# A change to a kernel

A Trainium2 kernel in Tile. Each change is traced through the code before it is run; then its result is given, and at the end why.

## The inputs

From the reference program:

~~~python
kernel_name = 'mk_seq_preln_d2_jaxref_r8_551a5b'
~~~

The reference program's inputs, by name, type and shape:

~~~text
L0_attn_x: float32 [4, 512, 128]
L0_attn_norm_m_w: float32 [128]
L0_attn_in_proj_w: float32 [512, 128]
L0_attn_conv_w: float32 [256, 1, 4]
L0_attn_conv_b: float32 [256]
L0_attn_x_proj_w: float32 [33, 256]
L0_attn_dt_w: float32 [256, 1]
L0_attn_dt_b: float32 [256]
L0_attn_A_log: float32 [256, 16]
L0_attn_D_skip: float32 [256]
L0_attn_out_proj_w: float32 [128, 256]
L0_attn_norm_attn_w: float32 [128]
L0_attn_q_w: float32 [128, 128]
L0_attn_k_w: float32 [64, 128]
L0_attn_v_w: float32 [64, 128]
L0_attn_o_w: float32 [128, 128]
L0_attn_norm_ffn_w: float32 [128]
L0_attn_gate_w: float32 [341, 128]
L0_attn_up_w: float32 [341, 128]
L0_attn_down_w: float32 [128, 341]
L0_ffn_W_fc: float32 [512, 128]
L0_ffn_ln_w: float32 [512]
L0_ffn_ln_b: float32 [512]
L0_ffn_W_proj: float32 [128, 512]
L1_attn_W_in: float32 [128, 512]
L1_attn_conv_w: float32 [4, 1, 256]
L1_attn_conv_b: float32 [256]
L1_attn_W_x: float32 [256, 96]
L1_attn_W_dt: float32 [64, 256]
L1_attn_b_dt: float32 [256]
L1_attn_A_log: float32 [256, 16]
L1_attn_D: float32 [256]
L1_attn_W_out: float32 [256, 128]
L1_ffn_router_w: float32 [128, 8]
L1_ffn_router_b: float32 [8]
L1_ffn_w1: float32 [8, 128, 1024]
L1_ffn_w2: float32 [8, 512, 128]
~~~

## The kernel

This version passes the check below.

~~~python
from contextlib import ExitStack
import concourse.bass as bass
import concourse.tile as tile
from concourse import mybir
from concourse._compat import with_exitstack
from concourse.masks import make_causal_mask, make_identity
F32 = mybir.dt.float32
I32 = mybir.dt.int32
BF16 = mybir.dt.bfloat16
U32 = mybir.dt.uint32
AF = mybir.ActivationFunctionType
ALU = mybir.AluOpType
AX = mybir.AxisListType
PSUM = bass.MemoryType.PSUM
DRAM = bass.MemoryType.DRAM
P = 128
B, T, D = 4, 512, 128
NT = T // P
INNER, NB = 256, 2
NS, KC = 16, 4
DTR1 = 64
HEADS, HD = 4, 32
FFN = 341
FCH = [(0, 128), (128, 128), (256, 85)]
HID, NHC = 512, 4
E, EF = 8, 512
NX = NT + E - 1
WX = 2 * EF + (EF // P) * D
NG = 2
SCALE = HD ** -0.5
NEG = -1e30
_WIDTHS = [
    ("norm_m", 1), ("norm_a", 1), ("norm_f", 1),
    ("cb0", NB), ("db0", NB), ("al0", NB * NS), ("ds0", NB),
    ("lnw", NHC), ("lnb", NHC),
    ("cb1", NB), ("db1", NB), ("al1", NB * NS), ("ds1", NB),
]
COLS, _at = {}, 0
for _n, _w in _WIDTHS:
    COLS[_n] = (_at, _w)
    _at += _w
NV = _at
class Net:
    def __init__(self, ctx, tc, a, out):
        self.tc, self.nc, self.a, self.out = tc, tc.nc, a, out
        pool = lambda name, bufs, **k: ctx.enter_context(tc.tile_pool(name=name, bufs=bufs, **k))
        self.const = pool("const", 1)
        self.tok = pool("tok", 2)
        self.feat = pool("feat", 2)
        self.scan = pool("scan", 2)
        self.small = pool("small", 2)
        self.p_mm = pool("p_mm", 3, space=PSUM)
        self.p_b = pool("p_b", 2, space=PSUM)
        self.p_y = pool("p_y", 1, space=PSUM)
        self.dram = pool("dram", 2, space=DRAM)
        self.x = [None] * B
    def c(self, name, shape, dtype=F32):
        return self.const.tile(shape, dtype, tag=name, name=name)
    def t4(self, name, bufs=None):
        return self.tok.tile([P, NT, D], F32, tag=name, name=name, bufs=bufs)
    def ft(self, name, shape, bufs=None, tag=None):
        return self.feat.tile(shape, F32, tag=tag or name, name=name, bufs=bufs)
    def big(self, name, shape):
        return self.ft(name, shape, tag="big")
    def mm(self, name):
        return self.p_mm.tile([P, T], F32, tag="mm", name=name)
    def mm4(self, name):
        return self.p_mm.tile([P, NT, D], F32, tag="mm", name=name)
    def sm(self, name, shape, bufs=None):
        return self.small.tile(shape, F32, tag=name, name=name, bufs=bufs)
    def vec(self, name):
        at, w = COLS[name]
        return self.vecs[:, at:at + w]
    def load(self, name, shape, view=None):
        t = self.c(f"w_{name}", shape)
        self.nc.sync.dma_start(out=t, in_=self.a[name] if view is None else view)
        return t
    def rows(self, name, chunks):
        w = self.a[name].shape[1]
        return self.load(name, [P, chunks, w], self.a[name].rearrange("(c p) n -> p c n", p=P))
    def setup(self):
        nc = self.nc
        self.load_x(0)
        self.vecs = self.load("vecs", [P, NV])
        self.taps, self.wz, self.step, self.wbc, self.neg_a = [], [], [], [], []
        self.projections(0, "in_proj_t", 1)
        self.ident = self.c("ident", [P, P])
        make_identity(nc, self.ident)
        self.causal = self.c("causal", [P, P])
        make_causal_mask(nc, self.causal, mask_val=NEG)
        self.nhalf = self.c("nhalf", [P, NT])
        nc.gpsimd.memset(self.nhalf, -0.5)
        self.ones = self.c("ones", [P, P])
        nc.gpsimd.memset(self.ones, 1.0)
        self.index = self.c("index", [P, NT, E])
        nc.gpsimd.iota(
            self.index, pattern=[[0, NT], [1, E]], base=-E, channel_multiplier=0,
            allow_small_or_imprecise_dtypes=True,
        )
        for layer in range(2):
            ex = self.c(f"expa{layer}", [P, NB * NS])
            nc.scalar.activation(ex, self.vec(f"al{layer}"), AF.Exp)
            na = self.c(f"nega{layer}", [P, NB * NS])
            nc.vector.tensor_scalar(na, ex, -1.0, None, ALU.mult)
            self.neg_a.append(na)
        pick = self.c("pick", [96, NS])
        nc.vector.tensor_tensor(pick, self.ident[:96, 0:NS], self.ident[:96, 32:32 + NS], ALU.add)
        nc.vector.tensor_tensor(pick, pick, self.ident[:96, 64:64 + NS], ALU.add)
        self.sel = self.c("sel", [96, NS, P], BF16)
        nc.vector.tensor_copy(self.sel, pick.unsqueeze(2).to_broadcast([96, NS, P]))
        self.xpad = []
        for k in range(2):
            t = self.c(f"xpad{k}", [P, KC - 1 + T])
            nc.gpsimd.memset(t[:, 0:KC - 1], 0.0)
            self.xpad.append(t)
        self.decay = []
        for k in range(3):
            t = self.c(f"decay{k}", [P, NG, T])
            nc.gpsimd.memset(t[:, :, 0:1], 0.0)
            self.decay.append(t)
        self.wout0 = self.rows("out_proj_t", NB)
        for b in range(1, B):
            self.load_x(b)
        self.wq = self.load("q_t", [D, D])
        self.wk = self.c("w_k_rep", [D, HEADS, HD])
        kt = self.a["k_t"]
        for h in range(HEADS):
            g = h // 2
            nc.sync.dma_start(out=self.wk[:, h, :], in_=kt[:, g * HD:(g + 1) * HD])
        self.wv = self.load("v_t", [D, 2 * HD])
        self.wo = self.load("o_t", [D, D])
        self.wg = self.load("gate_t", [D, FFN])
        self.wu = self.load("up_t", [D, FFN])
        self.wd = self.c("w_down", [P, len(FCH), D])
        for i, (f0, fn) in enumerate(FCH):
            nc.sync.dma_start(out=self.wd[:fn, i, :], in_=self.a["down_t"][f0:f0 + fn, :])
        raw = self.big("raw_fc", [D, HID])
        nc.sync.dma_start(out=raw, in_=self.a["fc_t"])
        self.wfc = self.ternary("fc", raw, [D, HID])
        raw = self.big("raw_pr", [P, NHC, D])
        nc.sync.dma_start(out=raw, in_=self.a["proj_t"].rearrange("(c p) n -> p c n", p=P))
        self.wpr = self.ternary("pr", raw, [P, NHC, D])
        self.projections(1, "win1", DTR1)
        self.wout1 = self.rows("wout1", NB)
        self.wr = self.load("router_w", [D, E])
        self.br = self.load("router_b", [P, E], self.a["router_b"].partition_broadcast(P))
        self.before = self.c("before", [P, P], BF16)
        nc.gpsimd.memset(self.before, 1.0)
        nc.gpsimd.affine_select(
            out=self.before, in_=self.before, pattern=[[1, P]], compare_op=ALU.is_gt,
            fill=0.0, base=0, channel_multiplier=-1,
        )
        self.ones_b = self.c("ones_b", [P, P], BF16)
        nc.gpsimd.memset(self.ones_b, 1.0)
        self.steps_k = self.c("steps_k", [P, E, NT])
        nc.gpsimd.iota(
            self.steps_k, pattern=[[0, E], [P, NT]], base=0, channel_multiplier=0,
            allow_small_or_imprecise_dtypes=True,
        )
        self.slot = self.c("slot", [P, NX, E])
        nc.gpsimd.iota(
            self.slot, pattern=[[1, NX], [0, E]], base=0, channel_multiplier=0,
            allow_small_or_imprecise_dtypes=True,
        )
        zero = self.big("zero", [P, NX, D])
        nc.gpsimd.memset(zero, 0.0)
        self.sorted = []
        for k in range(2):
            d = self.dram.tile([NX * P, D], F32, tag=f"sorted{k}", name=f"sorted{k}", bufs=1)
            nc.sync.dma_start(out=d.rearrange("(j p) d -> p j d", p=P), in_=zero)
            self.sorted.append(d)
    def projections(self, layer, win, dtr):
        nc = self.nc
        self.wz.append(self.load(f"z{layer}", [D, INNER], self.a[win][:, INNER:]))
        wx = self.ft("raw_in", [D, INNER], tag="pr", bufs=4)
        nc.sync.dma_start(out=wx, in_=self.a[win][:, :INNER])
        row = self.big("raw_cw", [P, KC, INNER])
        nc.sync.dma_start(
            out=row.rearrange("p k n -> p (k n)"), in_=self.a["cw_rows"][layer].partition_broadcast(P)
        )
        w = self.c(f"taps{layer}", [P, KC, INNER])
        nc.vector.tensor_tensor(w, row, wx.unsqueeze(1).to_broadcast([P, KC, INNER]), ALU.mult)
        self.taps.append(w)
        bc = self.ft("raw_bc", [P, NB, 2 * NS], tag="qT", bufs=1)
        nc.sync.dma_start(out=bc, in_=self.a[f"bc{layer}"].rearrange("(c p) n -> p c n", p=P))
        w = self.c(f"wbc{layer}", [P, NB, P])
        nc.gpsimd.memset(w, 0.0)
        for k in range(3):
            nc.gpsimd.tensor_copy(w[:, :, 32 * k:32 * k + NS], bc[:, :, 0:NS])
        nc.gpsimd.tensor_copy(w[:, :, 96:96 + NS], bc[:, :, NS:2 * NS])
        self.wbc.append(w)
        down = self.ft("raw_down", [DTR1, INNER], tag="pr", bufs=4)
        up = self.ft("raw_up", [DTR1, INNER], tag="pr", bufs=4)
        nc.sync.dma_start(out=down[:dtr], in_=self.a[f"down{layer}"])
        nc.sync.dma_start(out=up[:dtr], in_=self.a[f"up{layer}"])
        ps = self.mm("step_ps").rearrange("p (c n) -> p c n", c=NB)
        for c in range(NB):
            nc.tensor.matmul(
                ps[:, c, :], lhsT=down[:dtr, c * P:(c + 1) * P], rhs=up[:dtr], start=True, stop=True
            )
        w = self.c(f"step{layer}", [P, NB, INNER])
        nc.scalar.copy(w, ps)
        self.step.append(w)
    def ternary(self, name, raw, shape):
        nc = self.nc
        col = self.c(f"abs_{name}", [P, 1])
        nc.vector.tensor_reduce(
            col, raw, AX.X if len(shape) == 2 else AX.XY, ALU.add, apply_absolute_value=True
        )
        ps = self.mm(f"abs_ps_{name}")
        nc.tensor.matmul(ps[:, 0:1], lhsT=self.ones, rhs=col, start=True, stop=True)
        thr = self.c(f"thr_{name}", [P, 1])
        nc.vector.tensor_scalar(thr, ps[:, 0:1], 0.5 / (D * HID), 0.5e-6, ALU.mult, ALU.add)
        nthr = self.c(f"nthr_{name}", [P, 1])
        nc.vector.tensor_scalar(nthr, thr, -1.0, None, ALU.mult)
        low = self.big(f"low_{name}", shape)
        nc.vector.tensor_scalar(low, raw, nthr, None, ALU.is_lt)
        w = self.c(f"tern_{name}", shape)
        nc.vector.scalar_tensor_tensor(w, raw, thr, low, ALU.is_gt, ALU.subtract)
        return w
    def load_x(self, b):
        self.x[b] = self.tok.tile([P, NT, D], F32, tag="x", name=f"x_{b}", bufs=B)
        self.nc.sync.dma_start(out=self.x[b], in_=self.a["x"][b].rearrange("(t p) d -> p t d", p=P))
    def rstd(self, name, var, eps):
        nc = self.nc
        ve = self.sm("ve", [P, NT], bufs=4)
        nc.gpsimd.tensor_scalar(ve, var, eps, None, ALU.add)
        r = self.sm("r", [P, NT], bufs=4)
        nc.gpsimd.tensor_tensor(r, ve, self.nhalf, ALU.pow)
        return r
    def moments(self, name, parts):
        nc = self.nc
        mv = self.sm("mv", [P, NT, 2], bufs=4)
        for t, part in enumerate(parts):
            st = self.sm("st", [P, 6], bufs=4)
            nc.vector.bn_stats(st, part)
            nc.vector.bn_aggr(mv[:, t, :], st)
        return mv
    def layernorm(self, name, x):
        nc = self.nc
        mv = self.moments(name, [x[:, t, :] for t in range(NT)])
        r = self.rstd(name, mv[:, :, 1], 1e-5)
        y = self.t4("h", bufs=3) if name == "in" else self.t4("ln")
        for t in range(NT):
            nc.vector.tensor_scalar(
                y[:, t, :], x[:, t, :], mv[:, t, 0:1], r[:, t:t + 1], ALU.subtract, ALU.mult
            )
        return y
    def rmsnorm(self, name, x):
        nc = self.nc
        ss = self.sm("ss", [P, NT], bufs=4)
        y = self.t4("ln")
        for t in range(NT):
            nc.scalar.activation(y[:, t, :], x[:, t, :], AF.Square, scale=D ** -0.5, accum_out=ss[:, t:t + 1])
        r = self.rstd(name, ss, 1e-6)
        for t in range(NT):
            nc.vector.tensor_scalar(y[:, t, :], x[:, t, :], r[:, t:t + 1], None, ALU.mult)
        return y
    def transposed(self, x, scale=None, to=None):
        nc = self.nc
        ps = self.mm("tp")
        for t in range(NT):
            nc.tensor.transpose(ps[:, t * P:(t + 1) * P], x[:, t, :], self.ident)
        y = self.ft("xT", [P, T]) if to is None else to
        if scale is None:
            nc.scalar.copy(y, ps)
        else:
            nc.scalar.activation(y, ps, AF.Identity, scale=scale)
        return y
    def front(self, b, layer, x, scale=None):
        nc = self.nc
        cb, db = (self.vec(f"{n}{layer}") for n in ("cb", "db"))
        taps, wz, step = self.taps[layer], self.wz[layer], self.step[layer]
        self.fronts += 1
        xpad = self.xpad[self.fronts % 2]
        xT = self.transposed(x, scale, to=xpad[:, KC - 1:])
        yield
        xs = self.ft("xs", [P, NB, T])
        for c in range(NB):
            ps = self.mm("conv_ps")
            for k in range(KC):
                nc.tensor.matmul(
                    ps, lhsT=taps[:, k, c * P:(c + 1) * P], rhs=xpad[:, k:k + T],
                    start=(k == 0), stop=(k == KC - 1),
                )
            nc.scalar.activation(xs[:, c, :], ps, AF.Silu, bias=cb[:, c:c + 1])
            yield
        sz = self.ft("sz", [P, NB, T])
        for c in range(NB):
            ps = self.mm("z_ps")
            nc.tensor.matmul(
                ps, lhsT=wz[:, c * P:(c + 1) * P], rhs=xT, start=True, stop=True
            )
            nc.scalar.activation(sz[:, c, :], ps, AF.Silu)
        yield
        ps = self.mm("bc_ps")
        for c in range(NB):
            nc.tensor.matmul(
                ps, lhsT=self.wbc[layer][:, c, :], rhs=xs[:, c, :], start=(c == 0), stop=(c == NB - 1)
            )
        crow = self.ft("crow", [P, T], tag="f", bufs=5)
        nc.scalar.copy(crow[96:96 + NS, :], ps[96:96 + NS, :])
        cd = self.dram.tile([NS, T], F32, tag="cd", name="cd")
        nc.sync.dma_start(out=cd, in_=crow[96:96 + NS, :])
        parts = self.feat.tile([96, T], BF16, tag="parts", name="parts")
        rest = self.ft("rest", [96, T], tag="f", bufs=5)
        nc.scalar.copy(parts, ps[0:96, :])
        for lo, hi in ((32, 64), (64, 96)):
            nc.vector.tensor_tensor(rest[lo:hi, :], ps[lo:hi, :], parts[lo:hi, :], ALU.subtract)
            nc.vector.tensor_copy(parts[lo:hi, :], rest[lo:hi, :])
        nc.vector.tensor_tensor(parts[64:96, :], rest[64:96, :], parts[64:96, :], ALU.subtract)
        yield
        delta = self.ft("delta", [P, NB, T])
        du = self.ft("du", [P, NB, T])
        half = []
        for c in range(NB):
            v, e = self.ft("sp_v", [P, T], tag="f", bufs=5), self.ft("sp_e", [P, T], tag="f", bufs=5)
            ps = self.mm("dl_ps")
            for i in range(NB):
                nc.tensor.matmul(
                    ps, lhsT=step[:, i, c * P:(c + 1) * P], rhs=xs[:, i, :],
                    start=(i == 0), stop=(i == NB - 1),
                )
            nc.scalar.activation(v, ps, AF.Identity, bias=db[:, c:c + 1])
            nc.scalar.activation(e, ps, AF.Abs, bias=db[:, c:c + 1])
            half.append((v, e))
        yield
        for c, (v, e) in enumerate(half):
            nc.scalar.activation(e, e, AF.Exp, scale=-1.0)
        for c, (v, e) in enumerate(half):
            ln = self.ft("sp_l", [P, T], tag="f", bufs=5)
            nc.scalar.activation(ln, e, AF.Ln, bias=1.0)
            nc.vector.scalar_tensor_tensor(v, v, 0.0, e, ALU.max, ALU.add)
            nc.gpsimd.tensor_tensor(ln, ln, e, ALU.subtract)
            nc.vector.scalar_tensor_tensor(e, e, -0.5, e, ALU.mult, ALU.mult)
            nc.vector.scalar_tensor_tensor(ln, ln, 0.0, e, ALU.min, ALU.max)
            nc.gpsimd.tensor_tensor(delta[:, c, :], v, ln, ALU.add)
            nc.gpsimd.tensor_tensor(du[:, c, :], delta[:, c, :], xs[:, c, :], ALU.mult)
            yield
        self.m[b] = xs, sz, delta, du, parts, cd
    def scan_states(self, b, layer):
        nc = self.nc
        xs, sz, delta, du, parts, cd = self.m[b]
        ds, neg_a = self.vec(f"ds{layer}"), self.neg_a[layer]
        jobs = [(c, n) for c in range(NB) for n in range(0, NS, NG)]
        fed = {}
        def feed(k):
            c, n = jobs[k]
            b_n = self.p_b.tile([P, NG, T], F32, tag="b_n", name="b_n")
            for i in range(NG):
                nc.tensor.matmul(b_n[:, i, :], lhsT=self.sel[:, n + i, :], rhs=parts, start=True, stop=True)
            da = self.decay[k % 3]
            for i in range(NG):
                nc.scalar.activation(
                    da[:, i, 1:], delta[:, c, 1:], AF.Exp,
                    scale=neg_a[:, c * NS + n + i:c * NS + n + i + 1],
                )
            rep = self.scan.tile([P, NG, T], F32, tag="rep", name="rep", bufs=3)
            nc.sync.dma_start(
                out=rep.rearrange("p n t -> p (n t)"),
                in_=cd[n:n + NG, :].rearrange("n t -> (n t)").partition_broadcast(P),
            )
            fed[k] = b_n, da, rep
        def drain(k):
            c, n = jobs[k]
            if n == 0:
                y[c] = self.p_y.tile([P, T], F32, tag="y", name="y")
            hs = done[k]
            for i in range(NG):
                nc.tensor.matmul(
                    y[c], lhsT=self.ident, rhs=hs[:, i, :],
                    start=(n + i == 0), stop=(n + i == NS - 1),
                )
            if n + NG == NS:
                nc.vector.scalar_tensor_tensor(
                    xs[:, c, :], xs[:, c, :], ds[:, c:c + 1], y[c], ALU.mult, ALU.add
                )
        y, done = {}, {}
        feed(0)
        for k, (c, n) in enumerate(jobs):
            if k + 1 < len(jobs):
                feed(k + 1)
            b_n, da, rep = fed.pop(k)
            nc.vector.tensor_tensor(
                b_n, b_n, du[:, c, :].unsqueeze(1).to_broadcast([P, NG, T]), ALU.mult
            )
            hs = self.scan.tile([P, NG, T], F32, tag="hs", name="hs", bufs=4)
            nc.vector.tensor_tensor_scan(
                hs.rearrange("p n t -> p (n t)"), da.rearrange("p n t -> p (n t)"),
                b_n.rearrange("p n t -> p (n t)"), 0.0, ALU.mult, ALU.add,
            )
            nc.gpsimd.tensor_tensor(hs, hs, rep, ALU.mult)
            done[k] = hs
            if k >= 2:
                drain(k - 2)
            yield
        drain(len(jobs) - 2)
        drain(len(jobs) - 1)
    def back(self, b, layer):
        nc = self.nc
        xs, sz = self.m[b][:2]
        wout = self.wout0 if layer == 0 else self.wout1
        nc.gpsimd.tensor_tensor(xs, xs, sz, ALU.mult)
        po = self.mm4("out_ps")
        for t in range(NT):
            for c in range(NB):
                nc.tensor.matmul(
                    po[:, t, :], lhsT=xs[:, c, t * P:(t + 1) * P], rhs=wout[:, c, :],
                    start=(c == 0), stop=(c == NB - 1),
                )
        return po
    def front0(self, b):
        self.h[b] = self.layernorm("in", self.x[b])
        x = self.rmsnorm("m", self.h[b])
        yield
        yield from self.front(b, 0, x, self.vec("norm_m"))
    def scan0(self, b):
        yield from self.scan_states(b, 0)
    def back0(self, b):
        h = self.h[b]
        self.nc.vector.tensor_tensor(h, h, self.back(b, 0), ALU.add)
    def attention(self, b):
        nc = self.nc
        h = self.h[b]
        xT = self.transposed(self.rmsnorm("a", h), self.vec("norm_a"))
        qT = self.ft("qT", [P, T], bufs=1)
        ps = self.mm("q_ps")
        nc.tensor.matmul(ps, lhsT=self.wq, rhs=xT, start=True, stop=True)
        nc.scalar.mul(qT, ps, SCALE)
        kT = self.ft("kT", [P, T], bufs=1)
        ps = self.mm("k_ps")
        nc.tensor.matmul(ps, lhsT=self.wk.rearrange("p h d -> p (h d)"), rhs=xT, start=True, stop=True)
        nc.scalar.copy(kT, ps)
        v = self.ft("v", [P, NT, 2 * HD], bufs=1)
        ps = self.mm4("v_ps")
        for t in range(NT):
            nc.tensor.matmul(
                ps[:, t, :2 * HD], lhsT=xT[:, t * P:(t + 1) * P], rhs=self.wv, start=True, stop=True
            )
        nc.scalar.copy(v, ps[:, :, :2 * HD])
        yield
        oT = self.ft("oT", [P, T], bufs=1)
        for hd in range(HEADS):
            hp = slice(hd * HD, (hd + 1) * HD)
            probs = []
            for i in range(NT):
                nk = (i + 1) * P
                ps = self.mm("s_ps")
                nc.tensor.matmul(
                    ps[:, :nk], lhsT=qT[hp, i * P:nk], rhs=kT[hp, :nk], start=True, stop=True
                )
                nc.vector.tensor_tensor(ps[:, i * P:nk], ps[:, i * P:nk], self.causal, ALU.add)
                nm = self.sm("nm", [P, 1], bufs=4)
                nc.vector.tensor_reduce(nm, ps[:, :nk], AX.X, ALU.max, negate=True)
                pr = self.ft("pr", [P, T], bufs=4)
                s = self.sm("s", [P, 1], bufs=4)
                nc.scalar.activation(pr[:, :nk], ps[:, :nk], AF.Exp, bias=nm, accum_out=s)
                rs = self.sm("rs", [P, 1], bufs=4)
                nc.vector.reciprocal(rs, s)
                nc.vector.tensor_scalar(pr[:, :nk], pr[:, :nk], rs, None, ALU.mult)
                probs.append(pr)
                yield
            po = self.mm("o_ps")
            for j in range(NT):
                w = (NT - j) * P
                tp = self.mm("tp")
                for i in range(j, NT):
                    nc.tensor.transpose(
                        tp[:, (i - j) * P:(i - j + 1) * P], probs[i][:, j * P:(j + 1) * P], self.ident
                    )
                pT = self.ft("pT", [P, T])
                nc.scalar.copy(pT[:, :w], tp[:, :w])
                g = hd // 2
                nc.tensor.matmul(
                    po[hp, j * P:], lhsT=v[:, j, g * HD:(g + 1) * HD], rhs=pT[:, :w],
                    start=(j == 0), stop=(j == NT - 1),
                )
                yield
            nc.scalar.copy(oT[hp, :], po[hp, :])
        ps = self.mm4("oproj_ps")
        for t in range(NT):
            nc.tensor.matmul(
                ps[:, t, :], lhsT=oT[:, t * P:(t + 1) * P], rhs=self.wo, start=True, stop=True
            )
        nc.vector.tensor_tensor(h, h, ps, ALU.add)
        xT = self.transposed(self.rmsnorm("f", h), self.vec("norm_f"))
        hT = self.big("hT", [P, len(FCH), T])
        for i, (f0, fn) in enumerate(FCH):
            pg = self.mm("gate_ps")
            nc.tensor.matmul(pg[:fn, :], lhsT=self.wg[:, f0:f0 + fn], rhs=xT, start=True, stop=True)
            pu = self.mm("up_ps")
            nc.tensor.matmul(pu[:fn, :], lhsT=self.wu[:, f0:f0 + fn], rhs=xT, start=True, stop=True)
            sg = self.ft("sg", [P, T], tag="sa", bufs=3)
            nc.scalar.activation(sg[:fn, :], pg[:fn, :], AF.Silu)
            nc.vector.tensor_tensor(hT[:fn, i, :], sg[:fn, :], pu[:fn, :], ALU.mult)
        yield
        ps = self.mm4("down_ps")
        for t in range(NT):
            for i, (f0, fn) in enumerate(FCH):
                nc.tensor.matmul(
                    ps[:, t, :], lhsT=hT[:fn, i, t * P:(t + 1) * P], rhs=self.wd[:fn, i, :],
                    start=(i == 0), stop=(i == len(FCH) - 1),
                )
        nc.vector.tensor_tensor(h, h, ps, ALU.add)
        nc.gpsimd.tensor_tensor(self.x[b], self.x[b], h, ALU.add)
        yield
    def bitffn(self, b):
        nc = self.nc
        xT = self.transposed(self.layernorm("b", self.x[b]))
        g = self.big("gelu", [P, NT, HID])
        for t in range(NT):
            ps = self.mm("fc_ps")
            nc.tensor.matmul(ps, lhsT=xT[:, t * P:(t + 1) * P], rhs=self.wfc, start=True, stop=True)
            nc.scalar.activation(g[:, t, :], ps, AF.Gelu)
        yield
        mv = self.moments("h", [g[:, t, :] for t in range(NT)])
        r = self.rstd("h", mv[:, :, 1], 1e-5)
        for t in range(NT):
            nc.vector.tensor_scalar(
                g[:, t, :], g[:, t, :], mv[:, t, 0:1], r[:, t:t + 1], ALU.subtract, ALU.mult
            )
        gT = self.big("geluT", [P, NHC, T])
        lw, lb = self.vec("lnw"), self.vec("lnb")
        for c in range(NHC):
            tp = self.mm("tp")
            for t in range(NT):
                nc.tensor.transpose(tp[:, t * P:(t + 1) * P], g[:, t, c * P:(c + 1) * P], self.ident)
            nc.scalar.activation(
                gT[:, c, :], tp, AF.Identity, scale=lw[:, c:c + 1], bias=lb[:, c:c + 1]
            )
            yield
        ps = self.mm4("proj_ps")
        for t in range(NT):
            for c in range(NHC):
                nc.tensor.matmul(
                    ps[:, t, :], lhsT=gT[:, c, t * P:(t + 1) * P], rhs=self.wpr[:, c, :],
                    start=(c == 0), stop=(c == NHC - 1),
                )
        nc.vector.tensor_tensor(self.x[b], self.x[b], ps, ALU.add)
    def front1(self, b):
        x = self.layernorm("s", self.x[b])
        yield
        yield from self.front(b, 1, x)
    def scan1(self, b):
        yield from self.scan_states(b, 1)
    def back1(self, b):
        self.nc.vector.tensor_tensor(self.x[b], self.x[b], self.back(b, 1), ALU.add)
    def experts(self, b):
        nc = self.nc
        ln = self.layernorm("e", self.x[b])
        xT = self.transposed(ln)
        ps = self.mm4("router_ps")
        for t in range(NT):
            nc.tensor.matmul(
                ps[:, t, :E], lhsT=xT[:, t * P:(t + 1) * P], rhs=self.wr, start=True, stop=True
            )
        lg = self.sm("lg", [P, NT, E])
        nc.vector.tensor_tensor(lg, ps[:, :, :E], self.br.unsqueeze(1).to_broadcast([P, NT, E]), ALU.add)
        mx = self.sm("mx", [P, NT])
        nc.vector.tensor_reduce(mx, lg, AX.X, ALU.max)
        mxb = mx.unsqueeze(2).to_broadcast([P, NT, E])
        first = self.sm("first", [P, NT, E])
        nc.vector.tensor_tensor(first, lg, mxb, ALU.is_equal)
        nc.vector.tensor_tensor(first, first, self.index, ALU.mult)
        at = self.sm("at", [P, NT])
        nc.vector.tensor_reduce(at, first, AX.X, ALU.min)
        hot = self.sm("hot", [P, NT, E])
        nc.vector.tensor_tensor(hot, self.index, at.unsqueeze(2).to_broadcast([P, NT, E]), ALU.is_equal)
        nc.vector.tensor_tensor(lg, lg, mxb, ALU.subtract)
        nc.scalar.activation(lg, lg, AF.Exp)
        sum_e = self.sm("sum_e", [P, NT])
        nc.vector.tensor_reduce(sum_e, lg, AX.X, ALU.add)
        top = self.sm("top", [P, NT])
        nc.vector.reciprocal(top, sum_e)
        hb = self.small.tile([P, NT, E], BF16, tag="hot_b", name="hot_b")
        nc.vector.tensor_copy(hb, hot)
        rk = self.mm("rank_ps")[:, :NT * E].rearrange("p (t e) -> p t e", e=E)
        nc.tensor.matmul(rk, lhsT=self.before, rhs=hb, start=True, stop=False)
        for s in range(1, NT):
            nc.tensor.matmul(
                rk[:, s:, :], lhsT=self.ones_b, rhs=hb[:, :NT - s, :], start=False, stop=(s == NT - 1)
            )
        ct = self.mm("count_ps")[:, :E]
        for t in range(NT):
            nc.tensor.matmul(ct, lhsT=self.ones_b, rhs=hb[:, t, :], start=(t == 0), stop=(t == NT - 1))
        over = self.sm("over", [P, E, NT])
        nc.vector.tensor_tensor(over, ct.unsqueeze(2).to_broadcast([P, E, NT]), self.steps_k, ALU.is_gt)
        tiles = self.sm("tiles", [P, E])
        nc.vector.tensor_reduce(tiles, over, AX.X, ALU.add)
        end = self.sm("end", [P, E])
        nc.vector.tensor_tensor_scan(end, self.ones[:, :E], tiles, 0.0, ALU.mult, ALU.add)
        base = self.sm("base", [P, E])
        nc.vector.tensor_tensor(base, end, tiles, ALU.subtract)
        nc.vector.tensor_scalar(base, base, float(P), None, ALU.mult)
        at = self.sm("slot_of", [P, NT, E])
        nc.vector.tensor_tensor(at, base.unsqueeze(1).to_broadcast([P, NT, E]), rk, ALU.add)
        nc.vector.tensor_tensor(at, at, hot, ALU.mult)
        pos = self.sm("pos", [P, NT])
        nc.vector.tensor_reduce(pos, at, AX.X, ALU.add)
        posi = self.small.tile([P, NT], I32, tag="pos_i", name="pos_i")
        nc.vector.tensor_copy(posi, pos)
        past = self.sm("past", [P, NX, E])
        nc.vector.tensor_tensor(past, end.unsqueeze(1).to_broadcast([P, NX, E]), self.slot, ALU.is_le)
        own = self.sm("own", [P, NX])
        nc.vector.tensor_reduce(own, past, AX.X, ALU.add)
        nc.vector.tensor_scalar(own, own, float(E - 1), None, ALU.min)
        owni = self.small.tile([P, NX], I32, tag="own_i", name="own_i")
        nc.vector.tensor_copy(owni, own)
        srt = self.sorted[b % 2]
        for t in range(NT):
            nc.gpsimd.indirect_dma_start(
                out=srt, out_offset=bass.IndirectOffsetOnAxis(ap=posi[:, t:t + 1].bitcast(U32), axis=0),
                in_=ln[:, t, :], in_offset=None,
            )
        yield
        xg = self.big("xg", [P, NX, D])
        nc.sync.dma_start(out=xg, in_=srt.rearrange("(j p) d -> p j d", p=P))
        back = self.dram.tile([NX * P, D], F32, tag="back", name="back")
        for j in range(NX):
            e = nc.sync.value_load(owni[0:1, j:j + 1], min_val=0, max_val=E - 1)
            w = self.ft("w_x", [P, WX])
            nc.sync.dma_start(out=w, in_=self.a["wx_rows"][bass.ds(e, 1)].rearrange("o p n -> (o p) n"))
            tp = self.mm("tp")
            nc.tensor.transpose(tp[:, :P], xg[:, j, :], self.ident)
            xj = self.ft("xj", [P, P])
            nc.scalar.copy(xj, tp[:, :P])
            pa, pg = self.mm4("a_ps"), self.mm4("g_ps")
            for f in range(EF // P):
                nc.tensor.matmul(
                    pa[:, f, :], lhsT=w[:, f * P:(f + 1) * P], rhs=xj, start=True, stop=True
                )
            for f in range(EF // P):
                nc.tensor.matmul(
                    pg[:, f, :], lhsT=w[:, EF + f * P:EF + (f + 1) * P], rhs=xj, start=True, stop=True
                )
            sa = self.ft("sa", [P, EF // P, P], bufs=3)
            nc.scalar.activation(sa, pa, AF.Silu)
            nc.vector.tensor_tensor(sa, sa, pg, ALU.mult)
            ps = self.mm("w2_ps")
            for f in range(EF // P):
                nc.tensor.matmul(
                    ps[:, :D], lhsT=sa[:, f, :], rhs=w[:, 2 * EF + f * D:2 * EF + (f + 1) * D],
                    start=(f == 0), stop=(f == EF // P - 1),
                )
            yj = self.ft("yj", [P, D])
            nc.scalar.copy(yj, ps[:, :D])
            nc.sync.dma_start(out=back[j * P:(j + 1) * P, :], in_=yj)
            yield
        acc = self.t4("acc", bufs=1)
        for t in range(NT):
            nc.gpsimd.indirect_dma_start(
                out=acc[:, t, :], out_offset=None, in_=back,
                in_offset=bass.IndirectOffsetOnAxis(ap=posi[:, t:t + 1].bitcast(U32), axis=0),
            )
        nc.gpsimd.tensor_tensor(acc, acc, top.unsqueeze(2).to_broadcast([P, NT, D]), ALU.mult)
        nc.gpsimd.tensor_tensor(acc, acc, self.x[b], ALU.add)
        self.store(b, acc)
    def store(self, b, t):
        self.nc.sync.dma_start(out=self.out[b].rearrange("(t p) d -> p t d", p=P), in_=t)
    def dense(self, b):
        yield from self.attention(b)
        yield from self.bitffn(b)
    def run(self):
        self.h, self.m, self.fronts = [None] * B, [None] * B, 0
        self.setup()
        for _ in self.front0(0):
            pass
        order = [(0, 0), (0, 1), (0, 2), (1, 0), (0, 3), (1, 1), (1, 2), (1, 3)]
        scans, fronts = (self.scan0, self.scan1), (self.front0, self.front1)
        backs, after = (self.back0, self.back1), (self.dense, self.experts)
        for i, (layer, b) in enumerate(order):
            stages = [scans[layer](b)]
            if i > 0:
                l, r = order[i - 1]
                backs[l](r)
                stages.append(after[l](r))
            if i + 1 < len(order):
                l, r = order[i + 1]
                stages.append(fronts[l](r))
            together(*stages)
        self.back1(order[-1][1])
        together(self.experts(order[-1][1]))
def steps(g):
    return {"scan0": 17, "scan1": 17, "front0": 9, "front1": 9, "dense": 39, "experts": 13}[g.__name__]
def together(*stages):
    stages = [g for g in stages if g is not None]
    done = [0] * len(stages)
    while stages:
        i = min(range(len(stages)), key=lambda i: (done[i] + 0.5) / steps(stages[i]))
        done[i] += 1
        if next(stages[i], stages) is stages:
            del stages[i], done[i]
@with_exitstack
def tile_net(ctx: ExitStack, tc: tile.TileContext, a, out):
    Net(ctx, tc, a, out).run()
def _layout(i):
    import numpy as np
    g = {k: np.asarray(v) for k, v in i.items()}
    l0, f0, l1, f1 = "L0_attn_", "L0_ffn_", "L1_attn_", "L1_ffn_"
    def col(v):
        v = v.reshape(-1, P, *v.shape[1:])
        return np.swapaxes(v, 0, 1).reshape(P, -1)
    vecs = {
        "norm_m": col(g[l0 + "norm_m_w"]), "norm_a": col(g[l0 + "norm_attn_w"]),
        "norm_f": col(g[l0 + "norm_ffn_w"]),
        "cb0": col(g[l0 + "conv_b"]), "db0": col(g[l0 + "dt_b"]), "al0": col(g[l0 + "A_log"]),
        "ds0": col(g[l0 + "D_skip"]), "lnw": col(g[f0 + "ln_w"]), "lnb": col(g[f0 + "ln_b"]),
        "cb1": col(g[l1 + "conv_b"]),
        "db1": col(g[l1 + "b_dt"]), "al1": col(g[l1 + "A_log"]), "ds1": col(g[l1 + "D"]),
    }
    a = {
        "x": g[l0 + "x"],
        "vecs": np.concatenate([vecs[n] for n, _ in _WIDTHS], axis=1),
        "in_proj_t": g[l0 + "in_proj_w"].T, "bc0": g[l0 + "x_proj_w"][:2 * NS].T,
        "down0": g[l0 + "x_proj_w"][2 * NS:], "up0": g[l0 + "dt_w"].T, "out_proj_t": g[l0 + "out_proj_w"].T,
        "q_t": g[l0 + "q_w"].T, "k_t": g[l0 + "k_w"].T, "v_t": g[l0 + "v_w"].T,
        "o_t": g[l0 + "o_w"].T, "gate_t": g[l0 + "gate_w"].T, "up_t": g[l0 + "up_w"].T,
        "down_t": g[l0 + "down_w"].T, "fc_t": g[f0 + "W_fc"].T, "proj_t": g[f0 + "W_proj"].T,
        "win1": g[l1 + "W_in"], "bc1": g[l1 + "W_x"][:, DTR1:],
        "down1": g[l1 + "W_x"][:, :DTR1].T, "up1": g[l1 + "W_dt"],
        "wout1": g[l1 + "W_out"], "router_w": g[f1 + "router_w"], "router_b": g[f1 + "router_b"],
        "cw_rows": np.stack([g[l0 + "conv_w"][:, 0, :].T.reshape(-1), g[l1 + "conv_w"].reshape(-1)]),
        "wx_rows": np.concatenate(
            [g[f1 + "w1"], g[f1 + "w2"].reshape(E, EF // P, P, D).swapaxes(1, 2).reshape(E, P, -1)], axis=2
        ),
    }
    return {k: np.ascontiguousarray(v) for k, v in a.items()}
def kernel(**inputs):
    import concourse.bacc as bacc
    from concourse.bass_utils import run_bass_kernel_spmd
    nc = bacc.Bacc("TRN2", target_bir_lowering=False, num_devices=1)
    arrays = {f"in_{k}": v for k, v in _layout(inputs).items()}
    a = {
        k[3:]: nc.dram_tensor(k, v.shape, mybir.dt.from_np(v.dtype), kind="ExternalInput").ap()
        for k, v in arrays.items()
    }
    out = nc.dram_tensor("out", (B, T, D), F32, kind="ExternalOutput").ap()
    with tile.TileContext(nc) as tc:
        tile_net(tc, a, out)
    r = run_bass_kernel_spmd(nc, [arrays], core_ids=[0])
    return r.results[0]["out"]
~~~

## The check

Each version is built for the chip and then run in the instruction-level simulator with its race detector on. The run must end, and the outputs must be finite and agree with the reference within bounds. A version can fail by a data race, a semaphore race, a deadlock, NaN or inf, wrong values, a read of memory that it has not written, or a refusal by the build. The simulator fills memory that was never written with NaN and refuses most reads of bytes that still belong to an earlier tile. Tile gives a tile its slot at its first write; tiles of one tag take their slots in the order in which the code first writes them, while other ready work may be reordered; a deadlock over slots is found when the kernel is built.

## Change 1, to the kernel above

~~~diff
--- before.py
+++ after.py
@@ -98,10 +98,9 @@
             allow_small_or_imprecise_dtypes=True,
         )
         for layer in range(2):
-            ex = self.c(f"expa{layer}", [P, NB * NS])
-            nc.scalar.activation(ex, self.vec(f"al{layer}"), AF.Exp)
             na = self.c(f"nega{layer}", [P, NB * NS])
-            nc.vector.tensor_scalar(na, ex, -1.0, None, ALU.mult)
+            nc.scalar.activation(na, self.vec(f"al{layer}"), AF.Exp)
+            nc.vector.tensor_scalar(na, na, -1.0, None, ALU.mult)
             self.neg_a.append(na)
         pick = self.c("pick", [96, NS])
         nc.vector.tensor_tensor(pick, self.ident[:96, 0:NS], self.ident[:96, 32:32 + NS], ALU.add)
@@ -240,7 +239,7 @@
         nc = self.nc
         mv = self.moments(name, [x[:, t, :] for t in range(NT)])
         r = self.rstd(name, mv[:, :, 1], 1e-5)
-        y = self.t4("h", bufs=3) if name == "in" else self.t4("ln")
+        y = self.t4("h", bufs=4) if name == "in" else self.t4("ln")
         for t in range(NT):
             nc.vector.tensor_scalar(
                 y[:, t, :], x[:, t, :], mv[:, t, 0:1], r[:, t:t + 1], ALU.subtract, ALU.mult
@@ -490,7 +489,7 @@
             nc.tensor.matmul(pg[:fn, :], lhsT=self.wg[:, f0:f0 + fn], rhs=xT, start=True, stop=True)
             pu = self.mm("up_ps")
             nc.tensor.matmul(pu[:fn, :], lhsT=self.wu[:, f0:f0 + fn], rhs=xT, start=True, stop=True)
-            sg = self.ft("sg", [P, T], tag="sa", bufs=3)
+            sg = self.ft("sg", [P, T], tag="sa", bufs=2)
             nc.scalar.activation(sg[:fn, :], pg[:fn, :], AF.Silu)
             nc.vector.tensor_tensor(hT[:fn, i, :], sg[:fn, :], pu[:fn, :], ALU.mult)
         yield
@@ -613,29 +612,19 @@
                 in_=ln[:, t, :], in_offset=None,
             )
         yield
-        xg = self.big("xg", [P, NX, D])
-        nc.sync.dma_start(out=xg, in_=srt.rearrange("(j p) d -> p j d", p=P))
         back = self.dram.tile([NX * P, D], F32, tag="back", name="back")
-        for j in range(NX):
+        def load(j):
+            xg = self.ft("xg", [P, D], bufs=2)
+            nc.sync.dma_start(out=xg, in_=srt[j * P:(j + 1) * P, :])
             e = nc.sync.value_load(owni[0:1, j:j + 1], min_val=0, max_val=E - 1)
-            w = self.ft("w_x", [P, WX])
+            w = self.ft("w_x", [P, WX], bufs=2)
             nc.sync.dma_start(out=w, in_=self.a["wx_rows"][bass.ds(e, 1)].rearrange("o p n -> (o p) n"))
             tp = self.mm("tp")
-            nc.tensor.transpose(tp[:, :P], xg[:, j, :], self.ident)
+            nc.tensor.transpose(tp[:, :P], xg, self.ident)
             xj = self.ft("xj", [P, P])
             nc.scalar.copy(xj, tp[:, :P])
-            pa, pg = self.mm4("a_ps"), self.mm4("g_ps")
-            for f in range(EF // P):
-                nc.tensor.matmul(
-                    pa[:, f, :], lhsT=w[:, f * P:(f + 1) * P], rhs=xj, start=True, stop=True
-                )
-            for f in range(EF // P):
-                nc.tensor.matmul(
-                    pg[:, f, :], lhsT=w[:, EF + f * P:EF + (f + 1) * P], rhs=xj, start=True, stop=True
-                )
-            sa = self.ft("sa", [P, EF // P, P], bufs=3)
-            nc.scalar.activation(sa, pa, AF.Silu)
-            nc.vector.tensor_tensor(sa, sa, pg, ALU.mult)
+            return w, xj
+        def down(j, w, sa):
             ps = self.mm("w2_ps")
             for f in range(EF // P):
                 nc.tensor.matmul(
@@ -645,7 +634,29 @@
             yj = self.ft("yj", [P, D])
             nc.scalar.copy(yj, ps[:, :D])
             nc.sync.dma_start(out=back[j * P:(j + 1) * P, :], in_=yj)
+        ahead, last = load(0), None
+        for j in range(NX):
+            w, xj = ahead
+            pa = self.mm4("a_ps")
+            for f in range(EF // P):
+                nc.tensor.matmul(
+                    pa[:, f, :], lhsT=w[:, f * P:(f + 1) * P], rhs=xj, start=True, stop=True
+                )
+            sa = self.ft("sa", [P, EF // P, P], bufs=2)
+            nc.scalar.activation(sa, pa, AF.Silu)
+            pg = self.mm4("g_ps")
+            for f in range(EF // P):
+                nc.tensor.matmul(
+                    pg[:, f, :], lhsT=w[:, EF + f * P:EF + (f + 1) * P], rhs=xj, start=True, stop=True
+                )
+            nc.vector.tensor_tensor(sa, sa, pg, ALU.mult)
+            if last is not None:
+                down(j - 1, *last)
+            last = w, sa
+            if j + 1 < NX:
+                ahead = load(j + 1)
             yield
+        down(NX - 1, *last)
         acc = self.t4("acc", bufs=1)
         for t in range(NT):
             nc.gpsimd.indirect_dma_start(
@@ -660,36 +671,37 @@
     def dense(self, b):
         yield from self.attention(b)
         yield from self.bitffn(b)
+    def first(self, b):
+        self.back0(b)
+        yield from self.dense(b)
+    def second(self, b):
+        self.back1(b)
+        yield from self.experts(b)
     def run(self):
         self.h, self.m, self.fronts = [None] * B, [None] * B, 0
         self.setup()
         for _ in self.front0(0):
             pass
-        order = [(0, 0), (0, 1), (0, 2), (1, 0), (0, 3), (1, 1), (1, 2), (1, 3)]
-        scans, fronts = (self.scan0, self.scan1), (self.front0, self.front1)
-        backs, after = (self.back0, self.back1), (self.dense, self.experts)
-        for i, (layer, b) in enumerate(order):
-            stages = [scans[layer](b)]
-            if i > 0:
-                l, r = order[i - 1]
-                backs[l](r)
-                stages.append(after[l](r))
-            if i + 1 < len(order):
-                l, r = order[i + 1]
-                stages.append(fronts[l](r))
-            together(*stages)
-        self.back1(order[-1][1])
-        together(self.experts(order[-1][1]))
+        stages = []
+        for b in range(B):
+            stages += [(b, 1.0, self.scan0(b)), (B + b, 1.0, self.scan1(b))]
+            if b > 0:
+                stages.append((b - 1, 0.95, self.front0(b)))
+            stages.append((b + 1, 1.95, self.first(b)))
+            stages.append((b + 3, 0.95, self.front1(b)))
+            stages.append((b + B + 1, 1.0, self.second(b)))
+        issue(stages)
 def steps(g):
-    return {"scan0": 17, "scan1": 17, "front0": 9, "front1": 9, "dense": 39, "experts": 13}[g.__name__]
-def together(*stages):
-    stages = [g for g in stages if g is not None]
-    done = [0] * len(stages)
-    while stages:
-        i = min(range(len(stages)), key=lambda i: (done[i] + 0.5) / steps(stages[i]))
-        done[i] += 1
-        if next(stages[i], stages) is stages:
-            del stages[i], done[i]
+    return {
+        "scan0": 17, "scan1": 17, "front0": 9, "front1": 9, "first": 39, "second": 13,
+    }[g.__name__]
+def issue(stages):
+    due = [[at, long / steps(g), g] for at, long, g in stages]
+    while due:
+        s = min(due, key=lambda s: s[0])
+        s[0] += s[1]
+        if next(s[2], s) is s:
+            due.remove(s)
 @with_exitstack
 def tile_net(ctx: ExitStack, tc: tile.TileContext, a, out):
     Net(ctx, tc, a, out).run()
~~~

### Trace

1. The diff in order.
 - `setup`: `nega{layer}` now takes the Exp and is negated in place; `expa` goes.
 - `layernorm`: tag `h` goes from 3 to 4 bufs (2048 bytes each).
 - gate `sg` and experts' `sa`: tag `sa` goes from 3 to 2.
 - `experts`: `xg` leaves tag `big` for its own [P, D] tag with 2 bufs. `load(j)` runs one trip ahead, `down` runs one trip behind, and `pg` is allocated after the Silu of `pa`.
 - `first` and `second` wrap back plus dense/experts. `issue` replaces `together` with due times: `scan0(b)` at b, `front0(b)` at b-1, `first(b)` at b+1 over 1.95, `front1(b)` at b+3, `scan1(b)` at b+4, `second(b)` at b+5.

2. `nega`: ScalarE writes `na` from `al`, then VectorE reads and writes `na` in place at equal addresses. Tile orders that write-read pair with a semaphore. The later scan reads follow the negation. This closes.

3. Space. Growth is +2048 (`h`), -2048 (`sa`), +1024 (`xg`), -256 (`expa`), so +768 bytes. Added up in 32-byte units: const 52768, tok 22528, feat 104448, scan 28672, small 3968, total 212384. The Trainium skill's SBUF page gives about 208 KiB usable, which is 212992. The sum fits with a few hundred bytes over. PSUM stays at 3 + 4 + 1 = 8 banks.

4. Experts. At j = 0, `load(0)` takes w slot 0, then the body uses it, `last = w0, sa0`, and `load(1)` takes slot 1. At j = 1, `down(0, w0, sa0)` comes before `load(2)`, which needs slot 0. Is w0 still read after that first write? No, `down(0)` was its last reader. Tag `sa` has sa0 and sa1 live at j = 1; sa2 comes after `down(0)`. Could `sg` of a `first` land between and need a third slot? The last `first`, b = 3, starts at 4 and reaches its gates at about 5.65, while `second(0)` runs from 5. There `last` holds one `sa` across yields, and each `sg` is used and freed inside its own step, leaving a slot from the free pool. The last trip, j = 10, skips `load`, and `down(10)` follows the loop. `back` rows are all written before the gather. This closes.

5. Due times of scans and fronts. A scan has 16 yields, 17 nexts, the last at b + 16/17. A front has 9 yields, and its tenth next, which sets `self.m[b]`, falls at start + 0.95, before the scan at start + 1. `back0(b)` at b+1 follows `scan0(b)`. The slot pair of `xs` is reused at the third next of the front two later, after that back. This closes.

6. `first` yields: 1 after `v`, 32 in the heads, 1 after the gates, 1 after down, 5 in `bitffn`; 40 yields, 41 nexts. The last is nominally at b+1 + 40*0.05 = b+3, when `front1(b)` is due and would read `self.x[b]`. Does it come after? 1.95/39 rounds to 0.049999999999999996. Accumulating from 1 gives 3 minus about 12 units of 2^-52; from 2, 3 and 4 the sums also fall below b+3. So the projection add is issued before the layernorm. This closes, narrowly.

7. Two `first` generators now overlap, which the old `together` never allowed for `dense`: it ran each to its end. `first(0)` spans 1 to 3, `first(1)` starts at 2. Which tiles live over yields? `qT = self.ft("qT", [P, T], bufs=1)`, and likewise `kT`, `v` and `oT`, each with a single slot.

8. Run `first(0)`. Next 1 makes qT, kT and v. Nexts 2 to 9 are head 0, 10 to 17 head 1, 18 to 25 head 2, 26 to 33 head 3. Just under time 2 it has issued 21 nexts, or 20 with a rounding difference; either way part of head 2 and all of head 3 are still to come. They read `qT[hp, ...]`, `kT[hp, :nk]` and `v[:, j, ...]` of b = 0.

9. At time 2 `first(1)` issues its first next: `q_ps`, then `nc.scalar.mul(qT, ps, SCALE)`. This is the first write of the second qT, so it needs the only slot. The release of the first qT depends on all its accessors, including head 3's score matmuls, which are issued later in the code.

10. Could reordering rescue it by running the heads of b = 0 first? Each needs `ps = self.mm("s_ps")`, tag `mm`, 3 bufs. Tiles of one tag are first written in code order, so `q_ps`, `k_ps` and `v_ps` of b = 1 precede every remaining `s_ps` of b = 0. Each of those three is freed only by its copy into qT, kT or v. All three copies wait for slots held by b = 0: head 3 still reads kT in its scores and v in `po[hp, j * P:]`. So the three `mm` slots are held, and the next `s_ps` has none.

11. The cycle: qT(1) waits for qT(0)'s release; that waits for head 3's `s_ps` of b = 0; that waits for an `mm` slot; the slots wait for the copies into qT(1), kT(1) and v(1). No other reader frees any of them. The `h` tag was given a fourth buffer, but these four tags and `pr` (4 bufs, four probs held per head by each generator) were not widened.

12. Weighing. The Exp, the space total, the expert pipeline and the near tie at b+3 all close. The slot cycle between `first(0)` and `first(1)` follows from issue order alone on every schedule, and is found when the kernel is built, before any value can be computed. The forecast is a deadlock over tile slots.

Verdict before the run: it deadlocks (chance of passing: 4 in 100).

### Result

The version deadlocked.

~~~text
DeadlockException: Deadlock detected!
Tile qT_1262 (needed by I-1265, InstActivation from kernel.py::428) is waiting for a slot of tag 'qT' (without tag= or offset=, a tile's tag is its name) of pool 'feat' (bufs=1); all of that tag's slots are held by qT_714.
Tile kT_1266 (needed by I-1269, InstTensorCopy from kernel.py::432) is waiting for a slot of tag 'kT' (without tag= or offset=, a tile's tag is its name) of pool 'feat' (bufs=1); all of that tag's slots are held by kT_718.
Tile s_ps_1331 (needed by I-1332, InstMatmult from kernel.py::448) is waiting for a slot of tag 'mm' of pool 'p_mm' (bufs=3); all of that tag's slots are held by k_ps_1267, q_ps_1263, v_ps_1271.
Tile v_1270 (needed by I-1276, InstTensorCopy from kernel.py::439) is waiting for a slot of tag 'v' (without tag= or offset=, a tile's tag is its name) of pool 'feat' (bufs=1); all of that tag's slots are held by v_722.
If the tiles on a line above must be live at the same time, raise bufs= for their tag or give some of them another tag.
  line 750, in kernel: with tile.TileContext(nc) as tc:
~~~

## Trying a fix

Steps 7 to 11 found it: qT_1262, kT_1266 and v_1270 wait for qT_714, kT_718 and v_722, while s_ps_1331 waits for the mm slots of q_ps_1263, k_ps_1267 and v_ps_1271. A repair must end `first(b)` before `first(b + 1)`; a few hundred spare bytes cannot hold second copies.

~~~diff
--- before.py
+++ after.py
@@ -688,5 +688,5 @@
             if b > 0:
                 stages.append((b - 1, 0.95, self.front0(b)))
-            stages.append((b + 1, 1.95, self.first(b)))
+            stages.append((b + 1, 0.95, self.first(b)))
             stages.append((b + 3, 0.95, self.front1(b)))
             stages.append((b + B + 1, 1.0, self.second(b)))
~~~

The 41st next of `first(b)` now falls at b + 1 + 40 * 0.95 / 39, about b + 1.974, so every reader of its qT, kT, v, oT and pr is issued before b + 2. `first(3)` ends before `second(0)`, and `self.x[b]` is complete well before `front1(b)` at b + 3. Space stays at 212384 bytes of about 208 KiB. The denser interleaving holds at most `po` of tag mm across a yield; a hidden fault in the reordered experts is the remaining risk. Chance of passing: 88 in 100.

The patched version passed the check.

The pass confirms that the deadlock is gone and that the expert pipeline runs; it tests no hunk alone, and the patched version was not run on a chip. The patch cures the fault with more order than needed. "A repair must end `first(b)` before `first(b + 1)`" is false: to break this cycle it is enough that the part of `attention(b)` that reads qT, kT, v and oT, up to the matmuls into `oproj_ps`, is issued before the projections of `attention(b + 1)`. The overlap of two `first` generators is given up; splitting `first` after `attention` could keep part of it.

## Why change 1 failed

The rule comes from the statement of the check: tiles of one tag are first written in code order, so a score tile whose code comes later cannot pass the projections of the next batch. Before the change, `together` ran each `dense` to its end before the next began, so the single slots were never asked for by two batches at once.

On a chip. The build stops while the instructions are being ordered, so no program exists and nothing reaches a chip.

The trace in hindsight. Steps 7 to 11 decided it. Step 8 is off: "Just under time 2 it has issued 21 nexts"; the rounded sum of 20 additions is already 4 units of 2^-52 above 2, so it is 20, the value that the step gives only as an alternative. The finding does not depend on it. The space total of 212384 bytes recounts correctly, and so does the step 6 end for b = 0, 12 units of 2^-52 below 3. The patched version passed with the expert pipeline of step 4 in place. It moved the end of `first(b)` to about b + 1.974, so the near tie at b + 3 was never run.

To carry over. When a schedule change lets two instances of one generator overlap, list the tiles that live across its yields and compare each tag's `bufs` with the instances now live, then check whether another tag that both instances share, in PSUM or in SBUF, closes the cycle.
